# A change to a kernel

A Trainium2 kernel in raw Bass. Each change is traced through the code before it is run; then its result is given, and at the end why.

## The inputs

The reference program's inputs, by name, type and shape:

~~~text
x: float32 [16, 64, 128, 128]
L0_conv_wq: float32 [128, 128]
L0_conv_bq: float32 [128]
L0_conv_wk: float32 [128, 128]
L0_conv_bk: float32 [128]
L0_conv_wv: float32 [128, 128]
L0_conv_bv: float32 [128]
L0_conv_wo: float32 [128, 128]
L0_conv_bo: float32 [128]
L0_conv_w1: float32 [128, 512]
L0_conv_b1: float32 [512]
L0_conv_w2: float32 [512, 128]
L0_conv_b2: float32 [128]
L0_conv_ln1_g: float32 [128]
L0_conv_ln1_b: float32 [128]
L0_conv_ln2_g: float32 [128]
L0_conv_ln2_b: float32 [128]
~~~

## The kernel

This version passes the check below. Parts that the changes do not touch are left out, as marked.

~~~python
import numpy as np
import concourse.bass as bass
from concourse import mybir
from contextlib import ExitStack
F32 = mybir.dt.float32
BF16 = mybir.dt.bfloat16
F32R = mybir.dt.float32r
ALU = mybir.AluOpType
ACT = mybir.ActivationFunctionType
AX = mybir.AxisListType
P = 128
H, D = 8, 16
SEQS = 4
T = SEQS * P
FF = 512
FC = FF // P
HU = 4
VW = 32
BLK = 32
EPS = 1e-5
HI, MID, LO = range(3)
REST = 1
Q_PARTS = (HI, HI, HI, MID, MID, LO)
K_PARTS = (HI, MID, LO, HI, MID, HI)
PROD = len(Q_PARTS) * D
TWO_ONES = float(np.array([0x3F803F80], np.uint32).view(np.float32)[0])
# ... lines 27 to 33 stand in the diff
    G = n_seq // SEQS
    LAST = LEAD + (G - LEAD) // UNROLL * UNROLL
    assert UNROLL % 4 == 0 and LEAD < LAST < G
    x_g = x.rearrange("b r k m -> (b r) k m").rearrange("(g s) k m -> g k s m", s=SEQS)
    x_b = x.rearrange("b r k (j c) -> (b r k) j c", c=BLK).rearrange("(g t q) j c -> g j q t c", q=BLK, t=SEQS * P // BLK)
    out_g = out.rearrange("b r k m -> (b r) k m").rearrange("(g s) k m -> g k s m", s=SEQS)
    with ExitStack() as ctx:
        def sb(name, shape, dt=F32):
            return ctx.enter_context(nc.sbuf_tensor(name, shape, dt))
        def sem(name):
            return ctx.enter_context(nc.semaphore(name))
# ... lines 45 to 57 stand in the diff
        x_blocks = sb("x_blocks", [P, 2, SEQS * P])
        xT_sb, xT_parts = sb("xT_sb", [P, T]), sb("xT_parts", [P, 2, T], F32R)
        parts = sb("parts", [P, 2, 6, T], BF16)
        rest_sb = sb("rest_sb", [P, 2, T])
        stack = sb("stack", [PROD + MAXROWS, 4, 2, H, T], BF16)
        v_ones = sb("v_ones", [P, 4, SEQS, H, VW])
        max_sb = sb("max_sb", [P, 2, H, SEQS])
        max_parts = sb("max_parts", [H * SEQS, MAXROWS, P], BF16)
        prob_sb = sb("prob_sb", [P, 2, H * P])
        ob_sb = sb("ob_sb", [P, 2, HU * P])
# ... lines 68 to 81 stand in the diff
        ident_zero, ident_set, consts_set = sem("ident_zero"), sem("ident_set"), sem("consts_set")
        stack_ones_set, v_ones_set = sem("stack_ones_set"), sem("v_ones_set")
        bv_wide_set, w_products_done, consts_made = sem("bv_wide_set"), sem("w_products_done"), sem("consts_made")
        w1g_set, w_hi_set = sem("w1g_set"), sem("w_hi_set")
        x_loaded = [sem("x_loaded0"), sem("x_loaded1")]
# ... lines 87 to 97 stand in the diff
        n_done, m_done = sem("n_done"), sem("m_done")
        rest_made, mid_split, max_done, nT_lo, xT_lo = sem("rest_made"), sem("mid_split"), sem("max_done"), sem("nT_lo"), sem("xT_lo")
        max_hi, max_rest_made, max_mid, max_parts_made = sem("max_hi"), sem("max_rest_made"), sem("max_mid"), sem("max_parts_made")
# ... lines 101 to 109 stand in the diff
        def live(t, r, lag):
            return not isinstance(t, int) or 0 <= r - lag < G
        def upto(t, r, lag, per=1, plus=0):
            plus += per * (r - lag)
            if isinstance(t, int):
                return min(plus, per * G) if plus > 0 else None
            return t * per + plus if plus else t * per
        def upto_dma(t, r, lag, before=0, per=DMA):
            plus = per * ((r - lag) // 2 + 1 - before)
# ... lines 119 to 124 stand in the diff
            return (4, w + 2) if w < 2 else (3, w - 2)
        def iterate(eng, step, begin, first, last, lags):
            for r in range(begin, first):
                step(0, r)
            with eng.Fori(first, last - UNROLL + 1, UNROLL) as t:
                for r in range(UNROLL):
# ... lines 131 to 137 stand in the diff
        @block.sync
        def _(sp):
            def row(v):
                return v.rearrange("(a m) -> a m", a=1).broadcast_to([P, P])
            def by_feature(v):
                return v.rearrange("(h d a) -> d h a", h=H, a=1)
            def load_blocks(g, r):
                for j in range(P // BLK):
                    sp.dma_start(x_blocks[j * BLK:(j + 1) * BLK, r % 2].rearrange("q (t c) -> q t c", c=BLK), x_b[g, j]).then_inc(blocks_loaded[r % 2], DMA)
            load_blocks(0, 0)
# ... lines 148 to 154 stand in the diff
                             (bo_row[:], row(bo)), (b2_row[:], row(b2)), (be1_row[:], row(be1)),
                             (g1_row[:], row(g1)), (g2_row[:], row(g2)), (be2_row[:], row(be2))):
# ... lines 157 to 173 stand in the diff
        def _(pool):
            pool.memset(ident[:], 0.0).then_inc(ident_zero, 1)
            pool.wait_ge(ident_zero, 1)
            pool.affine_select(out=ident[:], in_=ident[:], compare_op=ALU.not_equal, fill=1.0, base=0,
                               pattern=[[-1, P]], channel_multiplier=1).then_inc(ident_set, 1)
# ... lines 179 to 184 stand in the diff
            def lo_part(t, r, c):
                pool.wait_ge(mid_split, upto(t, r, 0, per=2, plus=c + 1))
                if (v := upto_dma(t, r, 0, before=1, per=STACK_DMAS * DMA)) is not None:
                    pool.wait_ge(stack_loaded[r % 2], v)
                pool.tensor_tensor(parts[:, r % 2, 3 * c + LO], rest_sb[:, c], parts[:, r % 2, 3 * c + MID],
                                   ALU.subtract).then_inc(lo_split, 1)
            def normalise(t, r, half):
                pool.wait_ge(recip_made, upto(t, r, 4, per=2, plus=half + 1))
                if (v := upto(t, r, 4)) is not None:
                    pool.wait_ge(onT_made, v)
                pool.tensor_tensor(o_sb[:, 2 * half * P:2 * (half + 1) * P].rearrange("p (c d) -> p c d", d=D),
                                   ob_sb[:, half].rearrange("p (c w) -> p c w", w=VW)[:, :, 0:D],
                                   recip[:, half].unsqueeze(2).broadcast_to([P, 4 * HU, D]), ALU.mult).then_inc(o_normed, 1)
            def step(t, r):
                if live(t, r, 6):
                    pool.wait_ge(n_done, upto(t, r, 6, plus=1))
                    if (v := upto(t, r, 6)) is not None:
# ... lines 202 to 255 stand in the diff
            pool.wait_ge(stack_ones_set, 2)
# ... lines 257 to 267 stand in the diff
                act.dma_start(bv_col[at:at + D], col(bv[h * D:(h + 1) * D]),
                             allow_slow_non_contiguous=True).then_inc(consts_loaded, DMA)
            def hi_part(t, r, c):
                act.wait_ge((q_done, k_done)[c], upto(t, r, 0, plus=1))
                if (v := upto_dma(t, r, 0, before=1, per=STACK_DMAS * DMA)) is not None:
                    act.wait_ge(stack_loaded[r % 2], v)
                act.activation(parts[:, r % 2, 3 * c + HI], (A, C)[c][:], ACT.Identity,
                               bias=(bq_col, bk_col)[c][:]).then_inc(hi_split, 1)
            def mid_part(t, r, c):
                act.wait_ge(rest_made, upto(t, r, 0, per=2, plus=c + 1))
                act.activation(parts[:, r % 2, 3 * c + MID], rest_sb[:, c], ACT.Copy).then_inc(mid_split, 1)
            def relu(t, r, lag, c):
                act.wait_ge(f1_done, upto(t, r, lag, per=FC, plus=c + 1))
# ... lines 281 to 294 stand in the diff
                    act.wait_ge(sT_done, upto(t, r, lag, per=SEQS, plus=s + 1))
                    if (v := upto(t, r, lag, per=2, plus=s // 2)) is not None:
                        act.wait_ge(pv_done, v)
# ... lines 298 to 330 stand in the diff
                exponentials(t, r, 3)
# ... lines 332 to 346 stand in the diff
                        act.wait_ge(pv_done, v)
                    act.activation(v_ones[:, r % 4, :, :, 0:D], A[:].rearrange("p (s h d) -> p s h d", s=SEQS, h=H),
                                   ACT.Copy).then_inc(v_copied, 1)
                if live(t, r, -1):
# ... lines 351 to 367 stand in the diff
            def turn_x(t, r):
                dve.wait_ge(blocks_loaded[r % 2], upto_dma(t, r, 0, per=P // BLK * DMA))
                if (v := upto(t, r, 0)) is not None:
                    dve.wait_ge(v_done, v)
                if (v := upto(t, r, 0)) is not None:
                    dve.wait_ge(xT_lo, v)
                dve.transpose(xT_sb[:], x_blocks[:, r % 2]).then_inc(x_turned, 1)
            turn_x(0, 0)
            dve.wait_ge(qk_loaded, N_QK * DMA)
            for k, (w_parts, w_in) in enumerate(((wq_parts, wq_in), (wk_parts, wk_in))):
                w_hi, w_rest = (w_parts[:, part].rearrange("p (d h) -> p h d", h=H) for part in (HI, REST))
                dve.tensor_copy(w_hi, w_in[:]).then_inc(w_hi_set, 1)
                dve.wait_ge(w_hi_set, k + 1)
                dve.tensor_tensor(w_rest, w_in[:], w_hi.bitcast(F32), ALU.subtract).then_inc(qk_made, 1)
            def rest(t, r, c):
                dve.wait_ge(hi_split, upto(t, r, 0, per=2, plus=c + 1))
                if (v := upto(t, r, 0, per=2, plus=c - 1)) is not None:
                    dve.wait_ge(lo_split, v)
                dve.scalar_tensor_tensor(rest_sb[:, c], (A, C)[c][:], (bq_col, bk_col)[c][:],
                                         parts[:, r % 2, 3 * c + HI], ALU.add, ALU.subtract).then_inc(rest_made, 1)
            def turn_out(t, r, half):
                dve.wait_ge(pv_done, upto(t, r, 4, per=2, plus=half + 1))
                if (v := upto(t, r, 4, per=2, plus=half)) is not None:
                    dve.wait_ge(o_normed, v)
                dve.transpose(ob_sb[:, half].rearrange("p (s b f d) -> p s f b d", s=2, b=4, f=2),
                              oT_ps[:].rearrange("p (s f b q) -> p s f b q", s=2, f=2, b=4)).then_inc(oT_turned, 1)
            def invert(t, r, half):
                dve.wait_ge(oT_turned, upto(t, r, 4, per=2, plus=half + 1))
                dve.reciprocal(recip[:, half], ob_sb[:, half].rearrange("p (c w) -> p c w", w=VW)[:, :, D]).then_inc(recip_made, 1)
# ... lines 397 to 401 left out
            def row_max(t, r, w):
                lag, s = scored(w)
                if live(t, r, lag):
                    dve.wait_ge(s_done, upto(t, r, lag, per=SEQS, plus=s + 1))
                    if (v := upto(t, r, lag, plus=-1)) is not None:
                        dve.wait_ge(maxT_done, v)
                    dve.reduce_max(max_sb[:, (r - lag) % 2, :, s], s_ps[:].rearrange("p (h k) -> p h k", h=H),
# ... lines 409 to 432 stand in the diff
                    turn_out(t, r, 0)
                row_max(t, r, 0)
                if live(t, r, 5):
                    dve.wait_ge(wo_done, upto(t, r, 5, plus=1))
                    dve.wait_ge(xb_done, upto(t, r, 5, plus=1))
                    if (v := upto(t, r, 5)) is not None:
                        dve.wait_ge(n_done, v)
                    if (v := upto(t, r, 5)) is not None:
                        dve.wait_ge(mv1_done, v)
                    dve.tensor_tensor(z_sb[:], A[:].rearrange("p (s m) -> p s m", s=SEQS), xb_sb[:, (r - 5) % 4],
                                      ALU.add).then_inc(z_done, 1)
                    dve.wait_ge(z_done, upto(t, r, 5, plus=1))
# ... lines 445 to 477 stand in the diff
                if live(t, r, 2):
                    mT, max_rest = oT_ps[0:H * SEQS, 0:P], oT_ps[0:H * SEQS, P:2 * P]
                    dve.wait_ge(maxT_done, upto(t, r, 2, plus=1))
                    if (v := upto(t, r, 2, per=MAXROWS * DMA)) is not None:
                        dve.wait_ge(max_rows_loaded, v)
                    dve.tensor_scalar(max_parts[:, HI], mT, -1.0, None, ALU.mult).then_inc(max_hi, 1)
                    dve.wait_ge(max_hi, upto(t, r, 2, plus=1))
                    dve.scalar_tensor_tensor(max_rest, mT, -1.0, max_parts[:, HI],
                                             ALU.mult, ALU.subtract).then_inc(max_rest_made, 1)
# ... lines 487 to 489 left out
                    dve.tensor_tensor(max_parts[:, LO], max_rest, max_parts[:, MID],
                                      ALU.subtract).then_inc(max_parts_made, 1)
                row_max(t, r, 3)
                if live(t, r, 4):
                    turn_back(t, r)
            step(0, 0)
# ... lines 496 to 520 stand in the diff
                return ins
# ... lines 522 to 536 stand in the diff
                        ins = pe.matmul((B, C)[half][:, s * P:(s + 1) * P], h_sb[:, c, tok], w2_sb[:, c],
                                        start=c == 0, stop=c == FC - 1)
                ins.then_inc(f2_done, 1)
            def scores(t, r, w):
                lag, s = scored(w)
                if live(t, r, lag):
                    tok = slice(s * P, (s + 1) * P)
                    if s == 0:
                        pe.wait_ge(stack_loaded[(r - lag) % 2], upto_dma(t, r, lag, per=STACK_DMAS * DMA))
                    if (v := upto(t, r, lag, per=SEQS, plus=s)) is not None:
                        pe.wait_ge(max_done, v)
                    for h in range(H):
                        ins = pe.matmul(s_ps[:, h * P:(h + 1) * P], stack[0:PROD, (r - lag) % 4, 0, h, tok],
                                        stack[0:PROD, (r - lag) % 4, 1, h, tok], start=True, stop=True)
                    ins.then_inc(s_done, 1)
            def scores_turned(t, r, w):
                lag, s = attended(w)
                if live(t, r, lag):
                    tok = slice(s * P, (s + 1) * P)
                    if s == 0:
                        pe.wait_ge(max_rows_loaded, upto(t, r, lag, per=MAXROWS * DMA, plus=MAXROWS * DMA))
                    if (v := upto(t, r, lag, per=SEQS, plus=s)) is not None:
                        pe.wait_ge(exp_done, v)
                    for h in range(H):
                        ins = pe.matmul(sT_ps[:, h * P:(h + 1) * P], stack[:, (r - lag) % 4, 1, h, tok],
                                        stack[:, (r - lag) % 4, 0, h, tok], start=True, stop=True)
                    ins.then_inc(sT_done, 1)
            def attend(t, r, lag, half):
                pe.wait_ge(exp_done, upto(t, r, lag, per=SEQS, plus=2 * half + 2))
                pe.wait_ge(v_copied, upto(t, r, lag, plus=1))
                if (v := upto(t, r, lag, per=2, plus=half)) is not None:
                    pe.wait_ge(oT_turned, v)
                for k in range(2):
                    for h in range(H):
                        j, f = h % HU, h // HU
                        ins = pe.matmul(oT_ps[j * VW:(j + 1) * VW, (2 * k + f) * P:(2 * k + f + 1) * P],
                                        v_ones[:, (r - lag) % 4, 2 * half + k, h], prob_sb[:, k, h * P:(h + 1) * P],
                                        start=True, stop=True)
                ins.then_inc(pv_done, 1)
            def step(t, r):
                scores(t, r, 0)
                scores_turned(t, r, 0)
                if live(t, r, 5):
                    pe.wait_ge(onT_made, upto(t, r, 5, plus=1))
                    pe.wait_ge(v_copied, upto(t, r, 0))
                    for s in range(SEQS):
# ... lines 583 to 605 stand in the diff
                        pe.wait_ge(z_done, v)
# ... lines 607 to 613 stand in the diff
                    three_products(C[:], wk_parts[:], xT_parts).then_inc(k_done, 1)
                scores(t, r, 3)
                scores_turned(t, r, 3)
                if live(t, r, 2):
                    pe.wait_ge(max_done, upto(t, r, 2, per=SEQS, plus=SEQS))
                    if (v := upto(t, r, 4, per=2, plus=2)) is not None:
                        pe.wait_ge(oT_turned, v)
                    elif (v := upto(t, r, 2)) is not None:
# ... lines 622 to 637 stand in the diff
                    attend(t, r, 3, 0)
            pe.wait_ge(qk_loaded, N_QK * DMA)
            step(0, 0)
            pe.wait_ge(consts_loaded, N_CONST * DMA)
            pe.wait_ge(consts_set, N_SET)
            pe.wait_ge(bv_wide_set, 1)
            pe.matmul(s_ps[:, 0:P], bv_wide[:], wo_sb[:], start=True, stop=True).then_inc(w_products_done, 1)
            for c in range(FC):
                ins = pe.matmul(s_ps[:, T + c:T + c + 1], w1_sb[:, c * P:(c + 1) * P], be1_col[:], start=True, stop=True)
            ins.then_inc(w_products_done, 1)
# ... lines 648 to 654 stand in the diff
    import concourse.bacc as _bacc
    from concourse import mybir as _mybir
    from concourse.bass_utils import run_bass_kernel_spmd as _run
    nc = _bacc.Bacc("TRN2", target_bir_lowering=False, num_devices=1)
    arrays, args = {}, []
    for name in ["x"] + ["L0_conv_" + n for n in NAMES]:
        a = _np.ascontiguousarray(inputs[name])
        arrays[f"in_{name}"] = a
        args.append(nc.dram_tensor(f"in_{name}", a.shape, _mybir.dt.from_np(a.dtype), kind="ExternalInput").ap())
    out = nc.dram_tensor("out", arrays["in_x"].shape, F32, kind="ExternalOutput").ap()
    build(nc, *args, out)
    return _run(nc, [arrays], core_ids=[0]).results[0]["out"]
~~~

## The check

Each version is built for the chip and then run in the instruction-level simulator with its race detector on. The run must end, and the outputs must be finite and agree with the reference within bounds. A version can fail by a data race, a semaphore race, a deadlock, NaN or inf, wrong values, a read of memory that it has not written, or a refusal by the build. The simulator fills memory that was never written with NaN and refuses most reads of bytes that still belong to an earlier tile.

## Change 1, to the kernel above

~~~diff
--- before.py
+++ after.py
@@ -27,7 +27,7 @@
 STACK_DMAS = 2 * len(Q_PARTS)
 MAXROWS = 3
 UNROLL = 120
-LEAD = 8
+LEAD = 12
 DMA = 16
 def build(nc, x, wq, bq, wk, bk, wv, bv, wo, bo, w1, b1, w2, b2, g1, be1, g2, be2, out):
     n_seq = x.shape[0] * x.shape[1]
@@ -45,13 +45,12 @@
         wq_in, wk_in = sb("wq_in", [P, H, D]), sb("wk_in", [P, H, D])
         wq_parts, wk_parts = sb("wq_parts", [P, 2, P], F32R), sb("wk_parts", [P, 2, P], F32R)
         wv_sb, wo_sb = sb("wv_sb", [P, P]), sb("wo_sb", [P, P])
-        w1_sb, w2_sb = sb("w1_sb", [P, FF]), sb("w2_sb", [P, FC, P])
-        w1g_sb, w1_parts = sb("w1g_sb", [P, FF]), sb("w1_parts", [P, 2, FF], F32R)
+        w2_sb, w1_parts = sb("w2_sb", [P, FC, P]), sb("w1_parts", [P, 2, FF], F32R)
         bq_col, bk_col, bv_col, g1_col, be1_col = (sb(n, [P, 1]) for n in ("bq_col", "bk_col", "bv_col", "g1_col", "be1_col"))
         b1_col = sb("b1_col", [P, FC])
         bo_row, b2_row, be1_row, g1_row, g2_row, be2_row = (sb(n, [P, P]) for n in ("bo_row", "b2_row", "be1_row", "g1_row", "g2_row", "be2_row"))
         bv_wide, ident = sb("bv_wide", [P, P]), sb("ident", [P, P])
-        minus_half, minus_one, eps_sb = (sb(n, [P, SEQS]) for n in ("minus_half", "minus_one", "eps_sb"))
+        minus_half, minus_one, eps_sb = (sb(n, [P, 2, SEQS]) for n in ("minus_half", "minus_one", "eps_sb"))
         pause, pause_act = sb("pause", [P, 1]), sb("pause_act", [P, 1])
         x_sb = sb("x_sb", [P, 2, SEQS, P])
         xb_sb = sb("xb_sb", [P, 4, SEQS, P])
@@ -68,14 +67,17 @@
         recip = sb("recip", [P, 2, 4 * HU])
         o_sb = sb("o_sb", [P, T])
         onT_sb = sb("onT_sb", [P, T])
-        z_sb, n_sb, x1_sb = sb("z_sb", [P, SEQS, P]), sb("n_sb", [P, SEQS, P]), sb("x1_sb", [P, SEQS, P])
+        z_sb, n_sb, x1_sb = sb("z_sb", [P, SEQS, P]), sb("n_sb", [P, SEQS, P]), sb("x1_sb", [P, 2, SEQS, P])
         x1g_sb = sb("x1g_sb", [P, SEQS, P])
+        n_mem = nc.dram_tensor("n_mem", [2, T, P], F32).ap()
+        n_blocks, nT_sb = sb("n_blocks", [P, T]), sb("nT_sb", [P, T])
         nT_parts = sb("nT_parts", [P, 2, T], F32R)
         h_sb = sb("h_sb", [P, FC, T])
-        y_sb, m_sb, mg_sb = sb("y_sb", [P, SEQS, P]), sb("m_sb", [P, SEQS, P]), sb("mg_sb", [P, SEQS, P])
+        w1_sb, w1g_sb = h_sb[:, 0], h_sb[:, 1]
+        y_sb, m_sb, mg_sb = sb("y_sb", [P, 2, SEQS, P]), sb("m_sb", [P, SEQS, P]), sb("mg_sb", [P, SEQS, P])
         out_sb = sb("out_sb", [P, 2, SEQS, P])
-        st1, mv1, ve1, rs1, minus_m1, shift1 = sb("st1", [P, SEQS, 6]), sb("mv1", [P, SEQS, 2]), sb("ve1", [P, SEQS]), *(sb(n, [P, SEQS]) for n in ("rs1", "minus_m1", "shift1"))
-        st2, mv2, ve2, rs2, minus_m2, shift2 = sb("st2", [P, SEQS, 6]), sb("mv2", [P, SEQS, 2]), sb("ve2", [P, SEQS]), *(sb(n, [P, SEQS]) for n in ("rs2", "minus_m2", "shift2"))
+        st1, st2 = sb("st1", [P, SEQS, 6]), sb("st2", [P, SEQS, 6])
+        mv, ve, rs, minus_m, shift = sb("mv", [P, 2, SEQS, 2]), *(sb(n, [P, 2, SEQS]) for n in ("ve", "rs", "minus_m", "shift"))
         s_ps, sT_ps = (ctx.enter_context(nc.psum_tensor(n, [P, H * P], F32)) for n in ("s_ps", "sT_ps"))
         oT_ps, A, B, C = (ctx.enter_context(nc.psum_tensor(n, [P, T], F32)) for n in ("oT_ps", "bankA", "bankB", "bankC"))
         qk_loaded, qk_made, consts_loaded = sem("qk_loaded"), sem("qk_made"), sem("consts_loaded")
@@ -87,11 +89,12 @@
         blocks_loaded = [sem("blocks_loaded0"), sem("blocks_loaded1")]
         stack_loaded = [sem("stack_loaded0"), sem("stack_loaded1")]
         max_rows_loaded = sem("max_rows_loaded")
+        n_stored, n_blocks_loaded = sem("n_stored"), sem("n_blocks_loaded")
         out_stored = [sem("out_stored0"), sem("out_stored1")]
         q_done, k_done, v_done = sem("q_done"), sem("k_done"), sem("v_done")
         s_done, maxT_done, sT_done, pv_done = sem("s_done"), sem("maxT_done"), sem("sT_done"), sem("pv_done")
         wo_done = sem("wo_done")
-        nT_done, f1_done, f2_done = sem("nT_done"), sem("f1_done"), sem("f2_done")
+        n_turned, f1_done, f2_done = sem("n_turned"), sem("f1_done"), sem("f2_done")
         x_turned, xT_hi, hi_split, v_copied, exp_done = sem("x_turned"), sem("xT_hi"), sem("hi_split"), sem("v_copied"), sem("exp_done")
         nT_hi, h_ready = sem("nT_hi"), sem("h_ready")
         oT_turned, onT_made = sem("oT_turned"), sem("onT_made")
@@ -101,9 +104,8 @@
         recip_made, o_normed = sem("recip_made"), sem("o_normed")
         z_done, st1_done, mv1_done = sem("z_done"), sem("st1_done"), sem("mv1_done")
         y_done, st2_done, mv2_done = sem("y_done"), sem("st2_done"), sem("mv2_done")
-        xb_done, lo_split, ve1_done, rs1_done = sem("xb_done"), sem("lo_split"), sem("ve1_done"), sem("rs1_done")
-        x1g_done, x1_done, ve2_done, rs2_done = sem("x1g_done"), sem("x1_done"), sem("ve2_done"), sem("rs2_done")
-        shift1_done, shift2_done = sem("shift1_done"), sem("shift2_done")
+        xb_done, lo_split, ve_done, rs_done = sem("xb_done"), sem("lo_split"), sem("ve_done"), sem("rs_done")
+        x1g_done, x1_done, shift_done = sem("x1g_done"), sem("x1_done"), sem("shift_done")
         mg_done, out_ready = sem("mg_done"), sem("out_ready")
         def each_seq(row):
             return row[:].unsqueeze(1).broadcast_to([P, SEQS, P])
@@ -119,6 +121,8 @@
             if isinstance(t, int):
                 return plus if plus > 0 else None
             return t * (per // 2) + plus if plus else t * (per // 2)
+        def upto_chain(t, r):
+            return t + (r - 4)
         def scored(w):
             return (1, 0) if w == 3 else (2, w + 1)
         def attended(w):
@@ -131,7 +135,7 @@
                     step(t, r)
             for r in range(last, G + lags):
                 step(0, r)
-        N_QK, N_CONST, N_SET, N_MADE = 5, 11 + 2 * H, 3, 4
+        N_QK, N_CONST, N_SET, N_MADE = 5, 11 + 2 * H, 4, 4
         block = ctx.enter_context(nc.Block())
         def col(v):
             return v.rearrange("(p a) -> p a", a=1)
@@ -148,7 +152,7 @@
             for dst, src in ((wq_in[:].rearrange("p h d -> p (h d)"), wq), (wk_in[:].rearrange("p h d -> p (h d)"), wk), (wv_sb[:], wv),
                              (bq_col[:], by_feature(bq)), (bk_col[:], by_feature(bk))):
                 sp.dma_start(dst, src, allow_slow_non_contiguous=True).then_inc(qk_loaded, DMA)
-            for dst, src in ((w1_sb[:], w1),
+            for dst, src in ((w1_sb, w1),
                              (w2_sb[:], w2.rearrange("(c p) m -> p c m", p=P)),
                              (g1_col[:], col(g1)), (be1_col[:], col(be1)),
                              (b1_col[:], b1.rearrange("(c p) -> p c", p=P)),
@@ -157,17 +161,27 @@
                 sp.dma_start(dst, src, allow_slow_non_contiguous=True).then_inc(consts_loaded, DMA)
             sp.dma_start(x_sb[:, 0], x_g[0]).then_inc(x_loaded[0], DMA)
             def step(t, r):
-                if live(t, r, -1):
-                    if (v := upto(t, r, 0)) is not None:
-                        sp.wait_ge(x_turned, v)
-                    load_blocks(t + (r + 1), r + 1)
                 if live(t, r, 0):
                     for c, order in enumerate((Q_PARTS, K_PARTS)):
                         sp.wait_ge(lo_split, upto(t, r, 0, per=2, plus=c + 1))
                         for j, part in enumerate(order):
                             sp.dma_start(stack[j:PROD:len(Q_PARTS), r % 4, c].rearrange("d h x -> d (h x)"),
                                          parts[:, r % 2, 3 * c + part]).then_inc(stack_loaded[r % 2], DMA)
-            iterate(sp, step, 0, LEAD, LAST, 7)
+                if live(t, r, 5):
+                    sp.wait_ge(n_done, upto(t, r, 5, plus=1))
+                    sp.dma_start(n_mem[(r - 5) % 2].rearrange("(s k) m -> k s m", s=SEQS), n_sb[:]).then_inc(n_stored, DMA)
+                if live(t, r, -1):
+                    if (v := upto(t, r, 0)) is not None:
+                        sp.wait_ge(x_turned, v)
+                    load_blocks(t + (r + 1), r + 1)
+                if live(t, r, 5):
+                    sp.wait_ge(n_stored, upto(t, r, 5, per=DMA, plus=DMA))
+                    if (v := upto(t, r, 5)) is not None:
+                        sp.wait_ge(n_turned, v)
+                    for j in range(P // BLK):
+                        sp.dma_start(n_blocks[j * BLK:(j + 1) * BLK].rearrange("q (t c) -> q t c", c=BLK),
+                                     n_mem[(r - 5) % 2].rearrange("(t q) (j c) -> j q t c", q=BLK, c=BLK)[j]).then_inc(n_blocks_loaded, DMA)
+            iterate(sp, step, 0, LEAD, LAST, 5)
             sp.wait_ge(out_stored[(G - 2) % 2], upto_dma(0, G - 2, 0))
             sp.wait_ge(out_stored[(G - 1) % 2], upto_dma(0, G - 1, 0))
         @block.gpsimd
@@ -179,6 +193,7 @@
             pool.memset(minus_half[:], -0.5).then_inc(consts_set, 1)
             pool.memset(minus_one[:], -1.0).then_inc(consts_set, 1)
             pool.memset(eps_sb[:], EPS).then_inc(consts_set, 1)
+            pool.memset(mv[:], 0.0).then_inc(consts_set, 1)
             pool.memset(v_ones[:], 1.0).then_inc(v_ones_set, 1)
             pool.wait_ge(v_ones_set, 1)
             pool.memset(stack[PROD:PROD + MAXROWS, 2:4, 1].bitcast(F32), TWO_ONES).then_inc(stack_ones_set, 1)
@@ -202,54 +217,55 @@
                         pool.wait_ge(x1_done, v)
                     pool.tensor_tensor(x1g_sb[:], n_sb[:], each_seq(g1_row), ALU.mult).then_inc(x1g_done, 1)
                     pool.wait_ge(x1g_done, upto(t, r, 6, plus=1))
-                    if (v := upto(t, r, 6, per=2)) is not None:
+                    if (v := upto(t, r, 7, per=2)) is not None:
                         pool.wait_ge(y_done, v)
-                    pool.tensor_tensor(x1_sb[:], x1g_sb[:], each_seq(be1_row), ALU.add).then_inc(x1_done, 1)
-                if live(t, r, 5):
-                    pool.wait_ge(mv1_done, upto(t, r, 5, plus=1))
+                    pool.tensor_tensor(x1_sb[:, (r - 6) % 2], x1g_sb[:], each_seq(be1_row), ALU.add).then_inc(x1_done, 1)
+                if live(t, r, 5) or live(t, r, 8):
+                    if live(t, r, 5):
+                        pool.wait_ge(mv1_done, upto(t, r, 5, plus=1))
+                    if live(t, r, 8):
+                        pool.wait_ge(mv2_done, upto(t, r, 8, plus=1))
                     if (v := upto(t, r, 5)) is not None:
                         pool.wait_ge(n_done, v)
-                    pool.tensor_tensor(minus_m1[:], mv1[:, :, 0], minus_one[:], ALU.mult)
-                    pool.tensor_tensor(ve1[:], mv1[:, :, 1], eps_sb[:], ALU.add).then_inc(ve1_done, 1)
-                    pool.wait_ge(ve1_done, upto(t, r, 5, plus=1))
-                    pool.tensor_tensor(rs1[:], ve1[:], minus_half[:], ALU.pow).then_inc(rs1_done, 1)
-                    pool.wait_ge(rs1_done, upto(t, r, 5, plus=1))
-                    pool.tensor_tensor(shift1[:], minus_m1[:], rs1[:], ALU.mult).then_inc(shift1_done, 1)
+                    if (v := upto(t, r, 9, per=2, plus=2)) is not None:
+                        pool.wait_ge(m_done, v)
+                    pool.tensor_tensor(minus_m[:], mv[:, :, :, 0], minus_one[:], ALU.mult)
+                    pool.tensor_tensor(ve[:], mv[:, :, :, 1], eps_sb[:], ALU.add).then_inc(ve_done, 1)
+                    pool.wait_ge(ve_done, upto_chain(t, r))
+                    pool.tensor_tensor(rs[:], ve[:], minus_half[:], ALU.pow).then_inc(rs_done, 1)
+                    pool.wait_ge(rs_done, upto_chain(t, r))
+                    pool.tensor_tensor(shift[:], minus_m[:], rs[:], ALU.mult).then_inc(shift_done, 1)
+                if live(t, r, 6):
+                    pool.wait_ge(nT_hi, upto(t, r, 6, plus=1))
+                    if (v := upto(t, r, 6, per=FC)) is not None:
+                        pool.wait_ge(f1_done, v)
+                    pool.tensor_tensor(nT_parts[:, REST], nT_sb[:], nT_parts[:, HI].bitcast(F32), ALU.subtract).then_inc(nT_lo, 1)
                 if live(t, r, 4):
                     normalise(t, r, 0)
+                if live(t, r, 0):
+                    pool.wait_ge(xT_hi, upto(t, r, 0, plus=1))
+                    if (v := upto(t, r, 0)) is not None:
+                        pool.wait_ge(k_done, v)
+                    pool.tensor_tensor(xT_parts[:, REST], xT_sb[:], xT_parts[:, HI].bitcast(F32),
+                                       ALU.subtract).then_inc(xT_lo, 1)
                 if live(t, r, 1):
                     pool.wait_ge(x_loaded[(r - 1) % 2], upto_dma(t, r, 1))
                     if (v := upto(t, r, 5, plus=1)) is not None:
                         pool.wait_ge(z_done, v)
                     pool.tensor_tensor(xb_sb[:, (r - 1) % 4], x_sb[:, (r - 1) % 2], each_seq(bo_row),
                                        ALU.add).then_inc(xb_done, 1)
-                if live(t, r, 0):
-                    pool.wait_ge(xT_hi, upto(t, r, 0, plus=1))
-                    if (v := upto(t, r, 0)) is not None:
-                        pool.wait_ge(k_done, v)
-                    pool.tensor_tensor(xT_parts[:, REST], xT_sb[:], xT_parts[:, HI].bitcast(F32),
-                                       ALU.subtract).then_inc(xT_lo, 1)
-                if live(t, r, 7):
-                    pool.wait_ge(m_done, upto(t, r, 7, per=2, plus=2))
-                    if (v := upto(t, r, 7)) is not None:
+                if live(t, r, 8):
+                    pool.wait_ge(m_done, upto(t, r, 8, per=2, plus=2))
+                    if (v := upto(t, r, 8)) is not None:
                         pool.wait_ge(out_ready, v)
                     pool.tensor_tensor(mg_sb[:], m_sb[:], each_seq(g2_row), ALU.mult).then_inc(mg_done, 1)
-                    pool.wait_ge(mg_done, upto(t, r, 7, plus=1))
-                    if (v := upto_dma(t, r, 7, before=1)) is not None:
-                        pool.wait_ge(out_stored[(r - 7) % 2], v)
-                    pool.tensor_tensor(out_sb[:, (r - 7) % 2], mg_sb[:], each_seq(be2_row), ALU.add).then_inc(out_ready, 1)
-                if live(t, r, 6):
-                    pool.wait_ge(mv2_done, upto(t, r, 6, plus=1))
-                    if (v := upto(t, r, 6, per=2)) is not None:
-                        pool.wait_ge(m_done, v)
-                    pool.tensor_tensor(minus_m2[:], mv2[:, :, 0], minus_one[:], ALU.mult)
-                    pool.tensor_tensor(ve2[:], mv2[:, :, 1], eps_sb[:], ALU.add).then_inc(ve2_done, 1)
-                    pool.wait_ge(ve2_done, upto(t, r, 6, plus=1))
-                    pool.tensor_tensor(rs2[:], ve2[:], minus_half[:], ALU.pow).then_inc(rs2_done, 1)
-                    pool.wait_ge(rs2_done, upto(t, r, 6, plus=1))
-                    pool.tensor_tensor(shift2[:], minus_m2[:], rs2[:], ALU.mult).then_inc(shift2_done, 1)
                 if live(t, r, 4):
                     normalise(t, r, 1)
+                if live(t, r, 8):
+                    pool.wait_ge(mg_done, upto(t, r, 8, plus=1))
+                    if (v := upto_dma(t, r, 8, before=1)) is not None:
+                        pool.wait_ge(out_stored[(r - 8) % 2], v)
+                    pool.tensor_tensor(out_sb[:, (r - 8) % 2], mg_sb[:], each_seq(be2_row), ALU.add).then_inc(out_ready, 1)
                 if live(t, r, 0):
                     lo_part(t, r, 0)
                     lo_part(t, r, 1)
@@ -257,11 +273,11 @@
             step(0, 0)
             pool.wait_ge(consts_loaded, N_CONST * DMA)
             pool.wait_ge(consts_made, N_MADE)
-            iterate(pool, step, 1, LEAD, LAST, 7)
+            iterate(pool, step, 1, LEAD, LAST, 8)
         @block.scalar
         def _(act):
             act.wait_ge(consts_set, N_SET)
-            act.activation(pause_act[:], minus_one[:, 0:1], ACT.Exp)
+            act.activation(pause_act[:], minus_one[:, 0, 0:1], ACT.Exp)
             for h in range(H):
                 at = (h % HU) * VW + (h // HU) * D
                 act.dma_start(wo_sb[at:at + D], wo[h * D:(h + 1) * D]).then_inc(consts_loaded, DMA)
@@ -281,14 +297,15 @@
                 if (v := upto(t, r, lag, per=2)) is not None:
                     act.wait_ge(f2_done, v)
                 act.activation(h_sb[:, c], (B, C)[c % 2][:], ACT.Relu, bias=b1_col[:, c:c + 1]).then_inc(h_ready, 1)
-            def apply2(t, r, lag, half):
-                act.wait_ge(shift2_done, upto(t, r, lag, plus=1))
+            def apply2(t, r, lag):
+                act.wait_ge(shift_done, upto_chain(t, r))
                 if (v := upto(t, r, lag)) is not None:
                     act.wait_ge(mg_done, v)
-                for s in (2 * half, 2 * half + 1):
-                    ins = act.activation(m_sb[:, s], y_sb[:, s], ACT.Identity, bias=shift2[:, s:s + 1],
-                                         scale=rs2[:, s:s + 1])
-                ins.then_inc(m_done, 1)
+                for s in range(SEQS):
+                    ins = act.activation(m_sb[:, s], y_sb[:, (r - lag) % 2, s], ACT.Identity, bias=shift[:, 1, s:s + 1],
+                                         scale=rs[:, 1, s:s + 1])
+                    if s % 2 == 1:
+                        ins.then_inc(m_done, 1)
             def exponentials(t, r, w):
                 lag, s = attended(w)
                 if live(t, r, lag):
@@ -298,33 +315,33 @@
                     act.activation(prob_sb[:, s % 2], sT_ps[:], ACT.Exp, scale=float(D) ** -0.5).then_inc(exp_done, 1)
             def step(t, r):
                 exponentials(t, r, 0)
-                if live(t, r, 6):
-                    relu(t, r, 6, 2)
-                    relu(t, r, 6, 3)
+                if live(t, r, 7):
+                    relu(t, r, 7, 2)
+                    relu(t, r, 7, 3)
                 exponentials(t, r, 1)
-                if live(t, r, 7):
-                    apply2(t, r, 7, 1)
+                if live(t, r, 6):
+                    act.wait_ge(n_turned, upto(t, r, 6, plus=1))
+                    if (v := upto(t, r, 6, per=FC)) is not None:
+                        act.wait_ge(f1_done, v)
+                    if (v := upto(t, r, 6)) is not None:
+                        act.wait_ge(nT_lo, v)
+                    act.activation(nT_parts[:, HI], nT_sb[:], ACT.Copy).then_inc(nT_hi, 1)
+                if live(t, r, 5):
+                    act.wait_ge(shift_done, upto_chain(t, r))
+                    if (v := upto(t, r, 5)) is not None:
+                        act.wait_ge(x1g_done, v)
+                    for s in range(SEQS):
+                        ins = act.activation(n_sb[:, s], z_sb[:, s], ACT.Identity, bias=shift[:, 0, s:s + 1],
+                                             scale=rs[:, 0, s:s + 1])
+                    ins.then_inc(n_done, 1)
                 if live(t, r, 0):
                     act.wait_ge(x_turned, upto(t, r, 0, plus=1))
                     if (v := upto(t, r, 0)) is not None:
                         act.wait_ge(k_done, v)
                     act.activation(xT_parts[:, HI], xT_sb[:], ACT.Copy).then_inc(xT_hi, 1)
-                if live(t, r, 5):
-                    act.wait_ge(shift1_done, upto(t, r, 5, plus=1))
-                    if (v := upto(t, r, 5)) is not None:
-                        act.wait_ge(nT_done, v)
-                    if (v := upto(t, r, 5)) is not None:
-                        act.wait_ge(x1g_done, v)
-                    for s in range(SEQS):
-                        ins = act.activation(n_sb[:, s], z_sb[:, s], ACT.Identity, bias=shift1[:, s:s + 1],
-                                             scale=rs1[:, s:s + 1])
-                    ins.then_inc(n_done, 1)
+                if live(t, r, 8):
+                    apply2(t, r, 8)
                 exponentials(t, r, 2)
-                if live(t, r, 5):
-                    act.wait_ge(nT_done, upto(t, r, 5, plus=1))
-                    if (v := upto(t, r, 5, per=FC)) is not None:
-                        act.wait_ge(f1_done, v)
-                    act.activation(nT_parts[:, HI], B[:], ACT.Copy).then_inc(nT_hi, 1)
                 if live(t, r, 0):
                     hi_part(t, r, 0)
                     hi_part(t, r, 1)
@@ -332,15 +349,15 @@
                 if live(t, r, 0):
                     mid_part(t, r, 0)
                     mid_part(t, r, 1)
-                if live(t, r, 5):
-                    relu(t, r, 5, 0)
+                if live(t, r, 6):
+                    relu(t, r, 6, 0)
                 if live(t, r, 2):
                     act.wait_ge(max_parts_made, upto(t, r, 2, plus=1))
                     for part in range(MAXROWS):
                         act.dma_start(stack[PROD + part:PROD + part + 1, (r - 2) % 4, 0],
                                       max_parts[:, part]).then_inc(max_rows_loaded, DMA)
-                if live(t, r, 5):
-                    relu(t, r, 5, 1)
+                if live(t, r, 6):
+                    relu(t, r, 6, 1)
                 if live(t, r, 0):
                     act.wait_ge(v_done, upto(t, r, 0, plus=1))
                     if (v := upto(t, r, 3, per=2)) is not None:
@@ -351,17 +368,15 @@
                     if (v := upto(t, r, 0)) is not None:
                         act.wait_ge(xb_done, v)
                     act.dma_start(x_sb[:, (r + 1) % 2], x_g[t + (r + 1)]).then_inc(x_loaded[(r + 1) % 2], DMA)
-                if live(t, r, 7):
-                    act.wait_ge(out_ready, upto(t, r, 7, plus=1))
-                    act.dma_start(out_g[t + (r - 7)], out_sb[:, (r - 7) % 2]).then_inc(out_stored[(r - 7) % 2], DMA)
-                if live(t, r, 6):
-                    apply2(t, r, 6, 0)
+                if live(t, r, 8):
+                    act.wait_ge(out_ready, upto(t, r, 8, plus=1))
+                    act.dma_start(out_g[t + (r - 8)], out_sb[:, (r - 8) % 2]).then_inc(out_stored[(r - 8) % 2], DMA)
             act.wait_ge(qk_loaded, N_QK * DMA)
             act.wait_ge(v_ones_set, 1)
             step(0, 0)
             act.wait_ge(consts_loaded, N_CONST * DMA)
             act.wait_ge(consts_made, N_MADE)
-            iterate(act, step, 1, LEAD, LAST, 7)
+            iterate(act, step, 1, LEAD, LAST, 8)
         @block.vector
         def _(dve):
             dve.memset(stack[PROD:PROD + MAXROWS, 0:2, 1].bitcast(F32), TWO_ONES).then_inc(stack_ones_set, 1)
@@ -409,24 +424,24 @@
                                    AX.X).then_inc(max_done, 1)
             def add_y(t, r, half):
                 k = 2 * half
-                dve.wait_ge(f2_done, upto(t, r, 6, per=2, plus=half + 1))
-                dve.wait_ge(x1_done, upto(t, r, 6, plus=1))
-                if (v := upto(t, r, 6, per=2, plus=half - 1)) is not None:
+                dve.wait_ge(f2_done, upto(t, r, 7, per=2, plus=half + 1))
+                dve.wait_ge(x1_done, upto(t, r, 7, plus=1))
+                if (v := upto(t, r, 9, per=2, plus=2)) is not None:
                     dve.wait_ge(m_done, v)
-                if (v := upto(t, r, 6)) is not None:
+                if (v := upto(t, r, 7)) is not None:
                     dve.wait_ge(mv2_done, v)
-                dve.tensor_tensor(y_sb[:, k:k + 2], (B, C)[half][:, 0:2 * P].rearrange("p (s m) -> p s m", s=2),
-                                  x1_sb[:, k:k + 2], ALU.add).then_inc(y_done, 1)
+                dve.tensor_tensor(y_sb[:, (r - 7) % 2, k:k + 2], (B, C)[half][:, 0:2 * P].rearrange("p (s m) -> p s m", s=2),
+                                  x1_sb[:, (r - 7) % 2, k:k + 2], ALU.add).then_inc(y_done, 1)
             def statistics(t, r, lag, src, st, seqs, st_done):
                 for s in seqs:
                     ins = dve.bn_stats(st[:, s], src[:, s])
                 if seqs[-1] == SEQS - 1:
                     ins.then_inc(st_done, 1)
-            def aggregate(t, r, lag, st, mv, st_done, mv_done):
+            def aggregate(t, r, lag, st, norm, st_done, mv_done):
                 dve.wait_ge(st_done, upto(t, r, lag, plus=1))
                 dve.memset(pause[:], 0.0)
                 for s in range(SEQS):
-                    ins = dve.bn_aggr(mv[:, s], st[:, s])
+                    ins = dve.bn_aggr(mv[:, norm, s], st[:, s])
                 ins.then_inc(mv_done, 1)
             def step(t, r):
                 if live(t, r, 4):
@@ -445,33 +460,31 @@
                     statistics(t, r, 5, z_sb, st1, range(SEQS), st1_done)
                     if (v := upto(t, r, 5)) is not None:
                         dve.wait_ge(n_done, v)
-                    aggregate(t, r, 5, st1, mv1, st1_done, mv1_done)
+                    aggregate(t, r, 5, st1, 0, st1_done, mv1_done)
                 if live(t, r, 4):
                     invert(t, r, 0)
+                if live(t, r, 6):
+                    dve.wait_ge(n_blocks_loaded, upto(t, r, 6, per=P // BLK * DMA, plus=P // BLK * DMA))
+                    if (v := upto(t, r, 6)) is not None:
+                        dve.wait_ge(nT_lo, v)
+                    dve.transpose(nT_sb[:], n_blocks[:]).then_inc(n_turned, 1)
                 row_max(t, r, 1)
                 if live(t, r, 0) and (r > 0 or not isinstance(t, int)):
                     turn_x(t, r)
-                if live(t, r, 6):
+                if live(t, r, 7):
                     add_y(t, r, 0)
-                    dve.wait_ge(y_done, upto(t, r, 6, per=2, plus=1))
-                    statistics(t, r, 6, y_sb, st2, (0, 1), st2_done)
+                    dve.wait_ge(y_done, upto(t, r, 7, per=2, plus=1))
+                    statistics(t, r, 7, y_sb[:, (r - 7) % 2], st2, (0, 1), st2_done)
                     add_y(t, r, 1)
-                    dve.wait_ge(y_done, upto(t, r, 6, per=2, plus=2))
-                    statistics(t, r, 6, y_sb, st2, (2, 3), st2_done)
-                    if (v := upto(t, r, 6, per=2)) is not None:
-                        dve.wait_ge(m_done, v)
-                    aggregate(t, r, 6, st2, mv2, st2_done, mv2_done)
+                    dve.wait_ge(y_done, upto(t, r, 7, per=2, plus=2))
+                    statistics(t, r, 7, y_sb[:, (r - 7) % 2], st2, (2, 3), st2_done)
+                    dve.wait_ge(shift_done, upto_chain(t, r))
+                    aggregate(t, r, 7, st2, 1, st2_done, mv2_done)
                 if live(t, r, 4):
                     turn_out(t, r, 1)
                 row_max(t, r, 2)
                 if live(t, r, 4):
                     invert(t, r, 1)
-                if live(t, r, 5):
-                    dve.wait_ge(nT_hi, upto(t, r, 5, plus=1))
-                    if (v := upto(t, r, 5, per=FC)) is not None:
-                        dve.wait_ge(f1_done, v)
-                    dve.tensor_tensor(nT_parts[:, REST], B[:], nT_parts[:, HI].bitcast(F32),
-                                      ALU.subtract).then_inc(nT_lo, 1)
                 if live(t, r, 0):
                     rest(t, r, 0)
                     rest(t, r, 1)
@@ -496,25 +509,21 @@
             dve.wait_ge(consts_loaded, N_CONST * DMA)
             dve.wait_ge(consts_set, N_SET)
             dve.wait_ge(ident_set, 1)
-            dve.tensor_scalar(w1g_sb[:], w1_sb[:], g1_col[:], None, ALU.mult).then_inc(w1g_set, 1)
+            dve.tensor_scalar(w1g_sb, w1_sb, g1_col[:], None, ALU.mult).then_inc(w1g_set, 1)
             dve.wait_ge(w1g_set, 1)
-            dve.tensor_copy(w1_parts[:, HI], w1g_sb[:]).then_inc(w_hi_set, 1)
+            dve.tensor_copy(w1_parts[:, HI], w1g_sb).then_inc(w_hi_set, 1)
             dve.wait_ge(w_hi_set, 3)
-            dve.tensor_tensor(w1_parts[:, REST], w1g_sb[:], w1_parts[:, HI].bitcast(F32), ALU.subtract).then_inc(consts_made, 1)
+            dve.tensor_tensor(w1_parts[:, REST], w1g_sb, w1_parts[:, HI].bitcast(F32), ALU.subtract).then_inc(consts_made, 1)
             dve.tensor_scalar(bv_wide[:], ident[:], 0.0, bv_col[:], ALU.mult, ALU.add).then_inc(bv_wide_set, 1)
             dve.tensor_tensor(be1_row[:], be1_row[:], b2_row[:], ALU.add).then_inc(consts_made, 1)
             dve.wait_ge(w_products_done, 2)
             dve.tensor_tensor(bo_row[:], s_ps[:, 0:P], bo_row[:], ALU.add).then_inc(consts_made, 1)
             dve.tensor_tensor(b1_col[:], s_ps[:, T:T + FC], b1_col[:], ALU.add).then_inc(consts_made, 1)
-            iterate(dve, step, 1, LEAD, LAST, 6)
+            iterate(dve, step, 1, LEAD, LAST, 7)
         @block.tensor
         def _(pe):
             pe.wait_ge(ident_set, 1)
             pe.wait_ge(qk_made, 2)
-            def transposes(bank, srcs):
-                for k, src in enumerate(srcs):
-                    ins = pe.transpose(bank[:, k * P:(k + 1) * P], src, ident[:])
-                return ins
             def three_products(bank, w, xs):
                 for k, (a, b) in enumerate(((HI, HI), (HI, REST), (REST, HI))):
                     ins = pe.matmul(bank, w[:, a], xs[:, b], start=k == 0, stop=k == 2)
@@ -522,15 +531,17 @@
             def hidden(t, r, lag, c):
                 if c == 0:
                     pe.wait_ge(nT_lo, upto(t, r, lag, plus=1))
+                    if (v := upto(t, r, 7, per=2, plus=1)) is not None:
+                        pe.wait_ge(y_done, v)
                 elif c == 1:
                     pe.wait_ge(rest_made, upto(t, r, 0, per=2, plus=2))
-                    if not live(t, r, 0) and (v := upto(t, r, 6, per=2, plus=2)) is not None:
+                    if not live(t, r, 0) and (v := upto(t, r, 7, per=2, plus=2)) is not None:
                         pe.wait_ge(y_done, v)
                 else:
                     pe.wait_ge(h_ready, upto(t, r, lag, per=FC, plus=c - 1))
                 three_products((B, C)[c % 2][:], w1_parts[:, :, c * P:(c + 1) * P], nT_parts).then_inc(f1_done, 1)
             def down(t, r, half):
-                pe.wait_ge(h_ready, upto(t, r, 6, per=FC, plus=FC))
+                pe.wait_ge(h_ready, upto(t, r, 7, per=FC, plus=FC))
                 for s in range(2):
                     tok = slice((2 * half + s) * P, (2 * half + s + 1) * P)
                     for c in range(FC):
@@ -583,23 +594,18 @@
                         ins = pe.matmul(A[:, s * P:(s + 1) * P], onT_sb[:, s * P:(s + 1) * P], wo_sb[:],
                                         start=True, stop=True)
                     ins.then_inc(wo_done, 1)
-                if live(t, r, 6):
-                    hidden(t, r, 6, 2)
-                    hidden(t, r, 6, 3)
+                if live(t, r, 7):
+                    hidden(t, r, 7, 2)
+                    hidden(t, r, 7, 3)
                 scores(t, r, 1)
                 scores_turned(t, r, 1)
-                if live(t, r, 6):
+                if live(t, r, 7):
                     down(t, r, 0)
                     down(t, r, 1)
                 if live(t, r, 4):
                     attend(t, r, 4, 1)
                 scores(t, r, 2)
                 scores_turned(t, r, 2)
-                if live(t, r, 5):
-                    pe.wait_ge(n_done, upto(t, r, 5, plus=1))
-                    if (v := upto(t, r, 6, per=2, plus=1)) is not None:
-                        pe.wait_ge(y_done, v)
-                    transposes(B, [n_sb[:, s] for s in range(SEQS)]).then_inc(nT_done, 1)
                 if live(t, r, 0):
                     pe.wait_ge(xT_lo, upto(t, r, 0, plus=1))
                     if (v := upto(t, r, 5, plus=1)) is not None:
@@ -607,7 +613,7 @@
                     elif (v := upto(t, r, 0)) is not None:
                         pe.wait_ge(v_copied, v)
                     three_products(A[:], wq_parts[:], xT_parts).then_inc(q_done, 1)
-                    if (v := upto(t, r, 6, per=2, plus=2)) is not None:
+                    if (v := upto(t, r, 7, per=2, plus=2)) is not None:
                         pe.wait_ge(y_done, v)
                     elif (v := upto(t, r, 0, per=2)) is not None:
                         pe.wait_ge(rest_made, v)
@@ -622,16 +628,16 @@
                         pe.wait_ge(max_parts_made, v)
                     pe.transpose(oT_ps[0:H * SEQS, 0:P], max_sb[:, (r - 2) % 2].rearrange("p h s -> p (h s)"),
                                  ident[:]).then_inc(maxT_done, 1)
-                if live(t, r, 5):
-                    hidden(t, r, 5, 0)
+                if live(t, r, 6):
+                    hidden(t, r, 6, 0)
                 if live(t, r, 0):
                     pe.wait_ge(rest_made, upto(t, r, 0, per=2, plus=1))
                     for s in range(SEQS):
                         ins = pe.matmul(A[:, s * P:(s + 1) * P], xT_sb[:, s * P:(s + 1) * P],
                                         wv_sb[:], start=True, stop=True)
                     ins.then_inc(v_done, 1)
-                if live(t, r, 5):
-                    hidden(t, r, 5, 1)
+                if live(t, r, 6):
+                    hidden(t, r, 6, 1)
                 if live(t, r, 3):
                     if live(t, r, 2):
                         pe.wait_ge(max_parts_made, upto(t, r, 2, plus=1))
@@ -648,7 +654,7 @@
             pe.wait_ge(consts_made, N_MADE)
             pe.wait_ge(stack_ones_set, 2)
             pe.wait_ge(v_ones_set, 1)
-            iterate(pe, step, 1, LEAD, LAST, 6)
+            iterate(pe, step, 1, LEAD, LAST, 7)
 NAMES = ["wq", "bq", "wk", "bk", "wv", "bv", "wo", "bo", "w1", "b1", "w2", "b2", "ln1_g", "ln1_b", "ln2_g", "ln2_b"]
 def kernel(**inputs):
     import numpy as _np
~~~

### Trace

1. Hunks in order.
   - `LEAD` 8→12.
   - `w1_sb, w1g_sb` become views `h_sb[:, 0]`, `h_sb[:, 1]`. The constants become `[P, 2, SEQS]`.
   - `x1_sb` and `y_sb` gain two slots. New buffers are DRAM `n_mem`, and `n_blocks` and `nT_sb`. Both norms share `mv, ve, rs, minus_m, shift`.
   - New semaphores are `n_stored`, `n_blocks_loaded`, `n_turned`, `ve_done`, `rs_done`, `shift_done`. `upto_chain` is `t + (r - 4)`. `N_SET` is 4.
   - SP stores n to DRAM and reloads it in blocks, and `load_blocks` moves later.
   - Pool runs one joint chain and makes `nT_parts` REST. The feed-forward tail moves from lags 5/6/7 to 6/7/8.
   - ACT, DVE and PE follow: the DVE transposes `n_blocks`, and PE loses `transposes` on bank B.

2. Chain count. The chain runs when `live(t, r, 5) or live(t, r, 8)`, so r runs from 5 to G+7 without a gap. At r=5 the count becomes 1 = r-4, and at G+7 it becomes G+3, so every `upto_chain` wait names exactly the chain of its own step. The tail reaches it: Pool and ACT have lags 8, DVE and PE 7, SP 5.

3. Is `mv` read before it is written? At r=5 `mv[:, 1]` holds the memset zeros. That memset is one of four `consts_set` increments, DVE waits for `N_SET` before step 1, and Pool's read follows `mv1_done`. The result is pow(1e-5, -0.5), which is finite.
   - Overwrite of half 0: `aggregate` waits `n_done` ≥ r-5, meaning ACT step r-1, which waited for chain r-1.
   - Half 1: `dve.wait_ge(shift_done, upto_chain(t, r))` puts chain r first. At r=8 the chain asks `mv2_done` ≥ 1, given in DVE step 7. Both halves are ordered.

4. Can the chain overwrite `rs` or `shift` under ACT? The chain at r waits `n_done` ≥ r-5 and `m_done` ≥ 2(r-9)+2. At r=9 that is 2, apply2's total from step 8. The increments sit at s=1 and s=3, two per item. Covered.

5. `y_sb[:, (r - 7) % 2]` at r=9 reuses slot 0, item 0, which apply2 read in step 8. `add_y` waits `m_done` ≥ 2. `x1_sb` slot for item r-6 last held item r-8, and Pool waits `y_done` ≥ 2(r-7), the end of that item. Each slot is released before reuse.

6. The n path. ACT writes item r-5 in step r, SP waits `n_done` ≥ r-4, stores, waits `n_stored` ≥ 16(r-4), then loads with four DMAs. Does anything hold ACT's next `n_sb` write until the store has read it, now that the `nT_done` wait is gone? ACT at r first waits `n_turned` ≥ r-5; that DVE transpose waited for 64(r-5) on `n_blocks_loaded`, whose loads SP issued after `n_stored`. `x1g_done` ≥ r-5 covers Pool's read. At r=5 there is no predecessor.
   - The same chain protects `n_mem` slots, since item i-2 has been loaded before item i is stored.
   - SP's `n_turned` ≥ r-5 before loading protects `n_blocks` and keeps only one item's increments in flight. The Trainium skill's DMA page warns that two DMAs in flight on one semaphore can fill each other's count; within one item the full 64 is awaited, so it does not bite.

7. Layout. `n_mem` row s·128+k is token order. The load puts token 32t+q, feature 32j+c at partition 32j+q, column 32t+c. The vector skill page says the DVE transposes independent 32×32 blocks, giving feature 32j+c at partition, token 32t+q at column: the same form as `x_b` and `xT_sb`, and what `hidden` needs.

8. `nT_sb` is rewritten after `nT_lo` ≥ r-6; Pool's REST had waited `nT_hi`, so both readers are done. `nT_parts` is rewritten after `f1_done` ≥ 4(r-6). PE step r finishes chunks 2 and 3 of item r-7, so the count exists. Pool, an engine without PSUM access by the PSUM skill page, reads only SBUF here.

9. Banks B and C. At r=7: chunk 2 waits `h_ready` ≥ 1, chunk 3 ≥ 2, `down` ≥ 4. Then k into C waits `y_done` ≥ 2, chunk 0 of item 1 into B waits `y_done` ≥ 1, chunk 1 waits `rest_made` ≥ 16. At r=6, k takes `rest_made` ≥ 12 and B has had no user. For r ≥ G the `not live(t, r, 0)` branch waits `y_done`. Relu of chunk 0 waits `f2_done` ≥ 2(r-6). No two engines meet in a bank.

10. Does the order deadlock? Within step r:
    - DVE's z and aggregate 1 need PE's `wo`, then chain r runs with only step r-1 inputs from ACT.
    - DVE's transpose needs SP step r-1.
    - ACT's `nT_hi` needs that transpose, Pool's REST needs `nT_hi`, then `normalise(0)`, `xT_lo`, PE's q.
    - `turn_out(1)` waits `o_normed` ≥ 2(r-4)+1, now behind REST on Pool; REST depends on the DVE transpose, earlier in DVE's queue, and on ACT's `exponentials` 1, fed by PE before `attend`.
    - `xT_hi` needs `turn_x`, which follows the transpose and `row_max` 1, fed by PE's `scores` 1.
    - apply2 needs `mg_done` ≥ r-8, from step r-1.
    - SP's stack DMAs wait for `lo_split` of step r, and `load_blocks` for r+1 follows; nothing in step r needs blocks r+1.
    No cycle appears.

11. Aliased `w1`: ACT's first relu is at step 6, after `consts_made` ≥ 4; that follows DVE's reads of `w1_sb` and `w1g_sb` and, through `w_products_done` ≥ 2, PE's. T equals FF, so shapes match.

12. `LEAD` 12 is a multiple of 4, so `r % 2` and `r % 4` hold in the loop; the lowest loop value at t=12, r=0 is item 4 for lag 8. `LAST < G` depends on G; only a G with G-12 divisible by 120 would break it.

13. Space: the listed buffers add to 192,140 bytes per partition, within about 208 KiB, and 4,468 bytes under 192 KiB too. Semaphores fall by one.

14. No fault stands. The riskiest access is ACT's rewrite of `n_sb` while the store may still read it, closed by `act.wait_ge(n_turned, upto(t, r, 6, plus=1))`. The expectation is a pass, with residual doubt over G and the default kind of `n_mem`.

Verdict before the run: it passes the check (chance of passing: 86 in 100).

### Result

The version passed the check.

## Why change 1 passed

A near version failed with a data race:

~~~text
RaceCondition: Single-core race (core 0)
WRITE(mv) without proper synchronization with prior op READ(mv) which is Pool instruction #60, but this WRITE is only synchronized with Pool instructions through #57.
Prior Instruction I-6772 :  PL TensorTensor wait:S[n_done]>=2 out=[dt.float32@minus_m_set:[[8, 128], [1, 8]]] in=[dt.float32@mv_set:[[16, 128], [2, 8]], dt.float32@minus_one_set:[[8, 128], [1, 8]]] op=AluOpType.mult 
Current Instruction I-25164 : DVE BNStatsAggregate out=[dt.float32@mv_set+8:[[16, 128], [1, 2]]] in=[dt.float32@st2_set:[[24, 128], [1, 6]]] 
~~~

From that version to this one:

~~~diff
--- before.py
+++ after.py
@@ -479,6 +479,5 @@
                     dve.wait_ge(y_done, upto(t, r, 7, per=2, plus=2))
                     statistics(t, r, 7, y_sb[:, (r - 7) % 2], st2, (2, 3), st2_done)
-                    if live(t, r, 8):
-                        dve.wait_ge(shift_done, upto_chain(t, r))
+                    dve.wait_ge(shift_done, upto_chain(t, r))
                     aggregate(t, r, 7, st2, 1, st2_done, mv2_done)
                 if live(t, r, 4):
~~~

The easiest place to break is `mv`, which both norms now share. Every Pool chain reads both halves: `pool.tensor_tensor(minus_m[:], mv[:, :, :, 0], minus_one[:], ALU.mult)`. From r = 5 the chains run for norm 1, before norm 2 has any item. At r = 7 DVE makes its first `aggregate(t, r, 7, st2, 1, ...)`, which writes `mv[:, 1]` while chain 3 of the same step may still be reading it.

The line that keeps this right is the unconditional `dve.wait_ge(shift_done, upto_chain(t, r))`, which is `shift_done` ≥ 3 at r = 7. The third increment comes from `shift`, after both reads of `mv` in that chain.

The near version put this wait under `if live(t, r, 8)`, which is false only at r = 7 among the steps where this `aggregate` runs. Its message fits: the prior TensorTensor waits `n_done>=2`, so r - 5 = 2 and r = 7. The write is a BNStatsAggregate from `st2_set` at `mv_set+8`, the first element of half 1. It was ordered with Pool only through #57, while the read is #60.

The rule, that a write must wait for an earlier read on another engine, comes from the message; the architecture page of the Trainium skill says the same of unsynchronised engines. The chip was not run.

The trace in hindsight. The forecast was right. Step 3 decided it: it quoted the `shift_done` wait and concluded that it puts chain r ahead of the write to half 1, which is what the near version lacked at r = 7. Step 2 supplied the count r - 4.

One check was incomplete, without effect on the verdict. Step 12 looks only at `LAST < G`, which only a G with G-12 divisible by 120 breaks, but any G below 132 also breaks `assert UNROLL % 4 == 0 and LEAD < LAST < G`, since `LAST` then does not exceed `LEAD`; for G from 129 to 131 the old `LEAD` of 8 would have passed that assertion. Recounted, 192,140 bytes, the chain counts 1 and G+3, and one semaphore fewer all hold.

Step 12 left a doubt over G, though the printed shape of x and `SEQS` give it: 16 * 64 // 4 = 256. The pass settles that doubt and the one about the kind of `n_mem` for this build and simulator.

To carry over. When two pipeline stages come to share one buffer and one combined instruction reads both halves, check the first trip on which the later stage writes its half: the combined read already runs then for the earlier stage, so the wait must not hang on the later stage's own reader being live.
